# A change to a kernel

A Trainium2 kernel in raw Bass. Each change is traced through the code before it is run; then its result is given, and at the end why.

## The inputs

From the reference program:

~~~python
kernel_name = 'mk_xattn_seq_d1_seqx_r2_aae670'
_drawn_inputs = setup_inputs
def setup_inputs(seed: int=0):
    np.random.seed(seed)
    _w = jnp.asarray
    def _rec_inputs():
        import jax
        import jax.numpy as jnp
        _rk = jax.random.key(seed)
        x = -0.000125 + 0.9999 * jax.random.normal(jax.random.fold_in(_rk, 1), (8, 100, 1024), jnp.float32)
        _lenS = 100 - jax.random.randint(jax.random.fold_in(_rk, 7), (8,), 0, max(1, 100 // 4) + 1, jnp.int32)
        _lenS2 = 722 - jax.random.randint(jax.random.fold_in(_rk, 8), (8,), 0, max(1, 722 // 4) + 1, jnp.int32)
        _ctx_1024P = jax.random.normal(jax.random.fold_in(_rk, 11), (8, 16, 512), jnp.float32)
        _ctx_1024c = jax.random.dirichlet(jax.random.fold_in(_rk, 511), 0.3 * jnp.ones((16,), jnp.float32), (8, 722))
        _ctx_1024t = jnp.einsum('bsk,bkd->bsd', _ctx_1024c, _ctx_1024P)
        _ctx_1024t = _ctx_1024t * jax.lax.rsqrt(jnp.mean(jnp.square(_ctx_1024t)) + 1e-12) * 0.953939
        ctx_1024 = 4.13588e-05 + 0.999923 * (_ctx_1024t + 0.3 * jax.random.normal(jax.random.fold_in(_rk, 611), (8, 722, 512), jnp.float32))
        return (x, ctx_1024)
    x, ctx_1024 = _rec_inputs()
    def _L0_xattn_setup():
        import jax, jax.numpy as jnp
        import numpy as np
        EPS = 1e-06
        def _rmsnorm(x, w):
            var = jnp.mean(jnp.square(x), axis=-1, keepdims=True)
            return x * jax.lax.rsqrt(var + EPS) * w
        key = jax.random.key(seed)
        ks = jax.random.split(key, 6)
        B, N, M = (4, 2048, 1024)
        d_model, memory_dim = (1024, 512)
        hidden_states = jax.random.normal(ks[0], (B, N, d_model), dtype=jnp.float32)
        memory = jax.random.normal(ks[1], (B, M, memory_dim), dtype=jnp.float32)
        W_mem = jax.random.normal(ks[2], (d_model, memory_dim), dtype=jnp.float32) / np.sqrt(memory_dim)
        W_gate = jax.random.normal(ks[3], (d_model, 2 * d_model), dtype=jnp.float32) / np.sqrt(2 * d_model)
        b_gate = jax.random.normal(ks[4], (d_model,), dtype=jnp.float32) * 0.01
        norm_w = jnp.ones((d_model,), dtype=jnp.float32)
        return {'hidden_states': hidden_states, 'memory': memory, 'W_mem': W_mem, 'W_gate': W_gate, 'b_gate': b_gate, 'norm_w': norm_w}
    _L0_xattn_all = _L0_xattn_setup()
    _L0_xattn_in = {k: v for k, v in _L0_xattn_all.items() if k in ('W_mem', 'W_gate', 'b_gate', 'norm_w')}
    del _L0_xattn_all
    return {'x': x, 'ctx_1024': ctx_1024, 'L0_xattn_W_mem': _L0_xattn_in['W_mem'], 'L0_xattn_W_gate': _L0_xattn_in['W_gate'], 'L0_xattn_b_gate': _L0_xattn_in['b_gate'], 'L0_xattn_norm_w': _L0_xattn_in['norm_w']}
def setup_inputs(seed=0):
    import zlib
    import numpy as np
    out = dict(_drawn_inputs(seed))
    spreads = {'L0_xattn_norm_w': (1.0, 0.2)}
    factors = {'L0_xattn_b_gate': 50.344}
    for name, (base, spread) in spreads.items():
        noise = np.random.default_rng([zlib.crc32(name.encode()), seed]).standard_normal(out[name].shape)
        drawn = base * np.exp(spread * noise) if base else spread * noise
        out[name] = jnp.asarray(drawn.astype(out[name].dtype))
    for name, factor in factors.items():
        out[name] = (out[name] * factor).astype(out[name].dtype)
    return out
~~~

## The kernel

This version passes the check below. Parts that the changes do not touch are left out, as marked.

~~~python
from contextlib import ExitStack
import concourse.bass as bass
from concourse import mybir
B, N, D = 8, 100, 1024
M, C = 722, 512
P = 128
R = B * N
H = R // 2
KD, KC = D // P, C // P
MT = M // P
ML = M - MT * P
MH = M // 2
BANK = 512
WB = KD * P
EPS = 1e-6
WARM_UP = 34
NH = H // N
GROUPS = ((0, NH), (NH, NH // 2), (NH + NH // 2, NH // 2))
SP_STORES = ((0, 0, 2), (0, 2, 4), (0, 4, 6), (0, 6, 8), (1, 0, 2), (1, 4, 6), (2, 0, 2), (2, 4, 6))
ACT_STORES = ((1, 2, 4), (1, 6, 8), (2, 2, 4), (2, 6, 8))
J_MEM = 0
J_GX = J_MEM + KD // 2
J_MC = J_GX + KD
J_G2 = J_MC + KD // 2
STEPS = 2 * KD
PARTS = STEPS + 1
def build(nc, xT, ctxT, ctxN, w_mem, w_gate_x, w_mem_t, w_gate_mc, b_gate, norm_w, outT):
    F32, F32R = mybir.dt.float32, mybir.dt.float32r
    ALU, ACT, AX = mybir.AluOpType, mybir.ActivationFunctionType, mybir.AxisListType
    top = ExitStack()
    with top:
        def sb(scope, name, shape, dt=F32):
            return scope.enter_context(nc.sbuf_tensor(name, shape, dt))
        def sem(name):
            return top.enter_context(nc.semaphore(name))
        act_hi = sb(top, "act_hi", [P, KD, R], F32R)
        act_lo = sb(top, "act_lo", [P, KD, R], F32R)
        q_hi = sb(top, "q_hi", [P, KC, R], F32R)
        q_lo = sb(top, "q_lo", [P, KC, R], F32R)
        acc = sb(top, "acc", [P, KD, R])
        w_stage = sb(top, "w_stage", [P, 2, WB])
        w_hi = [sb(top, f"w_hi{i}", [P, WB], F32R) for i in range(2)]
        w_lo = [sb(top, f"w_lo{i}", [P, WB], F32R) for i in range(2)]
        ident = sb(top, "ident", [N, N])
        bias_t = sb(top, "bias_t", [P, KD])
        norm_t = sb(top, "norm_t", [P, KD])
        table_probe = sb(top, "table_probe", [P, 1])
# ... lines 48 to 61 left out
            probs = sb(attn, "probs", [N, M])
# ... lines 63 to 65 left out
        mc = sb(top, "mc", [P, KD, R])
        x_again = sb(top, "x_again", [P, KD, R])
        gate = sb(top, "gate", [P, 2, H])
        square = sb(top, "square", [P, 2, H])
        square_sum = sb(top, "square_sum", [P, 2, H])
        mean_w = sb(top, "mean_w", [P, 1])
        ones = sb(top, "ones", [N, P])
        minus_half = sb(top, "minus_half", [N, B])
        rms = sb(top, "rms", [N, B])
        rms_diag = sb(top, "rms_diag", [N, B, N])
        ps = top.enter_context(nc.psum_tensor("ps", [P, 8 * BANK], F32))
        def bank(i, cols, rows=P, at=0):
            return ps[0:rows, i * BANK + at:i * BANK + at + cols]
        scores = ps[0:N, 0:2 * (BANK + 1)].rearrange("p (h m) -> p h m", h=2)[:, :, 0:MH]
        GXB, PTB, PTB5, PCB = 2, 4, 5, 6
        G2B, MSB, RIB = 4, (6, 2, 1), (7, 3, 0)
# ... lines 82 to 90 left out
        w_hi_done, w_lo_done = sem("w_hi_done"), sem("w_lo_done")
# ... lines 92 to 104 left out
        mc_made = sem("mc_made")
        gate_made = sem("gate_made")
        mean_made = sem("mean_made")
        consts_set, idle_work_set = sem("consts_set"), sem("idle_work_set")
# ... lines 109 to 116 left out
        gate_summed = sem("gate_summed")
        gate_done = sem("gate_done")
        gated, fused = sem("gated"), sem("fused")
        squared, weighted = sem("squared"), sem("weighted")
        summed = sem("summed")
        mean_copied = sem("mean_copied")
        rooted = sem("rooted")
        diag_done = sem("diag_done")
        inv_made = sem("inv_made")
        mean_w_set = sem("mean_w_set")
        out_done = [sem(f"out_done{g}") for g in range(3)]
# ... lines 128 to 130 left out
        wg2_rows = w_gate_mc.rearrange("t p n -> (t p) n")
        out_v = outT.rearrange("(k p) r -> p k r", p=P)
        def store(eng, g, k, k_end):
            b0, n = GROUPS[g]
            rows = slice(b0 * N, (b0 + n) * N)
            eng.wait_ge(out_done[g], k_end)
            eng.dma_start(out_v[:, k:k_end, rows], acc[:, k:k_end, rows]).then_inc(stored, 16)
        block = top.enter_context(nc.Block())
        @block.sync
        def _(sp):
            def load_x(k):
                sp.dma_start(acc[:, k, :], xT[k * P:(k + 1) * P, :]).then_inc(x_in[k], 16)
            def load_w(j, src, slot):
                if not isinstance(j, int) or j >= 2:
                    sp.wait_ge(w_lo_done, j - 1)
                sp.dma_start(w_stage[:, slot, :], src).then_inc(w_in[slot], 16)
# ... lines 147 to 201 left out
            sp.wait_ge(mc_made, 1)
            sp.dma_start(x_again[:, :, :], xT.rearrange("(k p) r -> p k r", p=P)).then_inc(xa_in, 16)
            load_w(J_G2 + 1, w_gate_mc[1], 1)
            with sp.Fori(0, KD // 2 - 1) as i:
                for u in range(2):
                    load_w(J_G2 + 2 + 2 * i + u, wg2_rows[bass.ds((2 * i + u + 2) * P, P), :], u)
            with sp.Fori(0, KD // 2) as i:
                for u in range(2):
                    load_w(J_G2 + KD + 2 * i + u, wg2_rows[bass.ds((2 * i + u) * P, P), :], u)
# ... lines 211 to 214 left out
        def _(pe):
            def three(outs, weight, stream, first, last):
                (wh, wl), done = weight, None
                for wgt, part in ((wh, 0), (wh, 1), (wl, 0)):
                    for h, o in enumerate(outs):
                        done = nc.tensor.matmul(o, wgt, stream[h][part],
                                                start=first and wgt is wh and part == 0,
                                                stop=last and wgt is wl)
                return done
            def w_tile(slot, i):
                return w_hi[slot][:, i * P:(i + 1) * P], w_lo[slot][:, i * P:(i + 1) * P]
# ... lines 226 to 263 left out
            def step(b, slot, cuts):
# ... lines 265 to 288 left out
                for t in range(MT + 1):
                    rows = P if t < MT else ML
                    o = bank(PTB, N, P, t * N) if t < MT else bank(PTB5, N, ML, KC * N)
                    done = nc.tensor.transpose(o, probs[:, t * P:t * P + rows], ident[:, :])
                done.then_inc(probsT_made, 1)
                fill(2)
                pe.wait_ge(pt_lo_done, b + 1)
# ... lines 296 to 305 left out
                for c in range(KC):
                    done = nc.tensor.transpose(bank(PTB5, N, P, c * N), pc[:, c * P:(c + 1) * P],
                                               ident[:, :])
                done.then_inc(pcT_made, 1)
            pe.wait_ge(consts_set, 1)
            pe.wait_ge(q_lo_done, KC)
            step(0, 0, (0, 2, 5, 7, KD))
            CUTS = (0, 0, 4, 7, KD)
# ... lines 314 to 337 left out
            def gate_mc(t, h, slot, first=False, part=slice(0, H), psum=None, between=None):
                if part.start == 0:
                    pe.wait_ge(w_lo_done, J_G2 + 1 + t)
                if not first:
                    pe.wait_ge(gate_summed, t - 1 + (part.start > 0))
                for k in range(KD):
                    if first and slot == 0:
                        pe.wait_ge(mc_lo_done, k + 1)
                    stream = [(act_hi[:, k, h * H + part.start:h * H + part.stop],
                               act_lo[:, k, h * H + part.start:h * H + part.stop])]
                    o = bank(G2B + (slot if psum is None else psum), part.stop - part.start, P, part.start)
                    done = three([o], w_tile(slot, k), stream, k == 0, k == KD - 1)
                    if between is not None and k == between[0]:
                        between[1]()
                done.then_inc(gate_made, 1)
            def mean_square(g, done_sums):
                b0, n = GROUPS[g]
                pe.wait_ge(summed, done_sums)
                for i in range(n):
                    at = (b0 + i) % NH * N
                    done = nc.tensor.matmul(bank(MSB[g], 1, N, i), square_sum[:, b0 // NH, at:at + N],
                                            mean_w[:, :], start=True, stop=True)
                done.then_inc(mean_made, 1)
            def inverse(g):
                b0, n = GROUPS[g]
                pe.wait_ge(diag_done, b0 + n)
                for i in range(n):
                    done = nc.tensor.matmul(bank(RIB[g], N, P, i * N), ones[:, :], rms_diag[:, b0 + i, :],
                                            start=True, stop=True)
                done.then_inc(inv_made, 1)
            gate_mc(0, 0, 0, first=True)
            gate_mc(1, 0, 1, first=True)
            with pe.Fori(1, KD // 2) as i:
                gate_mc(2 * i, 0, 0)
                gate_mc(2 * i + 1, 0, 1)
            gate_mc(KD, 1, 0)
            gate_mc(KD + 1, 1, 1, between=(2, lambda: mean_square(0, KD)))
            gate_mc(KD + 2, 1, 0, between=(2, lambda: inverse(0)))
            gate_mc(KD + 3, 1, 1)
            with pe.Fori(KD // 2 + 2, STEPS // 2 - 1) as i:
                gate_mc(2 * i, 1, 0)
                gate_mc(2 * i + 1, 1, 1)
            gate_mc(STEPS - 2, 1, 0)
            gate_mc(STEPS - 1, 1, 1, part=slice(0, H // 2))
            gate_mc(STEPS - 1, 1, 1, part=slice(H // 2, H), psum=0)
            mean_square(1, STEPS)
            inverse(1)
            mean_square(2, PARTS)
            inverse(2)
        @block.scalar
        def _(act):
            def split_w(j, slot, free=None):
                act.wait_ge(w_in[slot], 8 * (j - slot) + 16)
                if free is not None:
                    act.wait_ge(*free)
                elif not isinstance(j, int) or j >= 2:
                    act.wait_ge(w_used, j - 1)
                nc.scalar.activation(w_hi[slot][:, :], w_stage[:, slot, :], ACT.Copy).then_inc(w_hi_done, 1)
            def split_x(k):
                act.wait_ge(x_in[k], 16)
                nc.scalar.activation(act_hi[:, k, :], acc[:, k, :], ACT.Copy).then_inc(x_hi_done, 1)
# ... lines 399 to 499 left out
            def mc_tile(k, u):
                act.wait_ge(mc_made, k + 1)
                src = ps[:, 2 * u * BANK:(2 * u + 2) * BANK].rearrange("p (h m) -> p h m", h=2)[:, :, 0:H]
                nc.scalar.activation(act_hi[:, bass.ds(k, 1), :].rearrange("p k (h r) -> p (k h) r", h=2), src,
                                     ACT.Copy)
                nc.scalar.activation(mc[:, bass.ds(k, 1), :].rearrange("p k (h r) -> p (k h) r", h=2), src,
                                     ACT.Copy).then_inc(mc_saved, 1)
            def mc_pair(q, slot):
                mc_tile(2 * q, 0)
                mc_tile(2 * q + 1, 1)
                split_w(J_MC + 2 + q, slot, (mc_made, 2 * q + 2))
            with act.Fori(0, KD // 4) as i:
                q = 2 * i
                mc_pair(q, 0)
                mc_pair(q + 1, 1)
            def sigmoid(t, k, slot, part=slice(0, H)):
                act.wait_ge(gate_summed, t + 1)
                nc.scalar.activation(gate[:, slot, part], gate[:, slot, part], ACT.Sigmoid,
                                     bias=bias_t[:, bass.ds(k, 1)]).then_inc(gate_done, 1)
            def finish(t, k, h, slot, part=slice(0, H), between=None):
                act.wait_ge(fused, t + 1)
                if not isinstance(t, int) or t >= 2:
                    act.wait_ge(summed, t - 1)
                rows = acc[:, bass.ds(k, 1), h * H + part.start:h * H + part.stop].rearrange("p k r -> p (k r)")
                nc.scalar.activation(square[:, slot, part], rows, ACT.Square).then_inc(squared, 1)
                if between is not None:
                    between()
                act.wait_ge(squared, t + 1)
                nc.scalar.activation(rows, rows, ACT.Copy, scale=norm_t[:, bass.ds(k, 1)]).then_inc(weighted, 1)
            def gate_step(t, k, h, slot, first=False):
                split_w(J_G2 + 2 + t, slot, (gate_made, t + 1))
                sigmoid(t, k, slot)
                if not first:
                    finish(t - 1, k - 1, h, 1 - slot)
            gate_step(0, 0, 0, 0, first=True)
            gate_step(1, 1, 0, 1)
            with act.Fori(1, KD // 2) as i:
                gate_step(2 * i, 2 * i, 0, 0)
                gate_step(2 * i + 1, 2 * i + 1, 0, 1)
            finish(KD - 1, KD - 1, 0, 1)
            gate_step(KD, 0, 1, 0, first=True)
            gate_step(KD + 1, 1, 1, 1)
            with act.Fori(KD // 2 + 1, STEPS // 2 - 1) as i:
                gate_step(2 * i, 2 * i - KD, 1, 0)
                gate_step(2 * i + 1, 2 * i + 1 - KD, 1, 1)
            finish(STEPS - 3, KD - 3, 1, 1)
            sigmoid(STEPS - 2, KD - 2, 0)
            finish(STEPS - 2, KD - 2, 1, 0,
                   between=lambda: sigmoid(STEPS - 1, KD - 1, 1, slice(0, H // 2)))
            finish(STEPS - 1, KD - 1, 1, 1, slice(0, H // 2),
                   between=lambda: sigmoid(STEPS, KD - 1, 0, slice(H // 2, H)))
            finish(STEPS, KD - 1, 1, 0, slice(H // 2, H))
# ... lines 552 to 554 left out
        def _(dve):
            def minus(out, whole, hi):
                return nc.vector.tensor_tensor(out, whole, hi.bitcast(F32), ALU.subtract)
            def split_w(j, slot):
                dve.wait_ge(w_hi_done, j + 1)
                minus(w_lo[slot][:, :], w_stage[:, slot, :], w_hi[slot][:, :]).then_inc(w_lo_done, 1)
            def split_x(k):
                dve.wait_ge(x_hi_done, k + 1)
                minus(act_lo[:, k, :], acc[:, k, :], act_hi[:, k, :]).then_inc(x_lo_done, 1)
# ... lines 564 to 653 left out
            nc.vector.memset(ones[:, :], 1.0).then_inc(mean_w_set, 1)
            nc.vector.memset(minus_half[:, :], -0.5).then_inc(mean_w_set, 1)
            nc.vector.memset(square_sum[:, :, :], 0.0).then_inc(mean_w_set, 1)
            def mc_tile(k, u):
                dve.wait_ge(mc_saved, k + 1)
                minus(*(a[:, bass.ds(k, 1), :].rearrange("p k r -> p (k r)") for a in (act_lo, mc, act_hi)))\
                    .then_inc(mc_lo_done, 1)
            def mc_pair(q, slot):
                mc_tile(2 * q, 0)
                mc_tile(2 * q + 1, 1)
                split_w(J_MC + 2 + q, slot)
            with dve.Fori(0, KD // 4) as i:
                q = 2 * i
                mc_pair(q, 0)
                mc_pair(q + 1, 1)
            dve.wait_ge(mean_w_set, 4)
            dve.wait_ge(xa_in, 16)
            def sum_squares(t, h, slot, part=slice(0, H)):
                dve.wait_ge(squared, t + 1)
                if not isinstance(t, int) or t > 0:
                    dve.wait_ge(summed, t)
                nc.vector.tensor_tensor(square_sum[:, h, part], square_sum[:, h, part], square[:, slot, part],
                                        ALU.add).then_inc(summed, 1)
            def gate_step(t, k, h, slot, more=True, meanwhile=(), then=(), part=slice(0, H)):
                rows, mc_rows, xa_rows = (
                    a[:, bass.ds(k, 1), h * H + part.start:h * H + part.stop].rearrange("p k r -> p (k r)")
                    for a in (acc, mc, x_again))
                g = gate[:, slot, part]
                dve.wait_ge(gate_made, t + 1)
                nc.vector.tensor_tensor(g, bank(G2B + slot, part.stop - part.start, P, part.start), rows,
                                        ALU.add).then_inc(gate_summed, 1)
                for work in meanwhile:
                    work()
                if more:
                    split_w(J_G2 + 2 + t, slot)
                dve.wait_ge(gate_done, t + 1)
                nc.vector.tensor_tensor(g, g, mc_rows, ALU.mult).then_inc(gated, 1)
                for work in then:
                    work()
                dve.wait_ge(gated, t + 1)
                nc.vector.tensor_tensor(rows, g, xa_rows, ALU.add).then_inc(fused, 1)
            def mean_plus_eps(g):
                b0, n = GROUPS[g]
                dve.wait_ge(mean_made, g + 1)
                nc.vector.tensor_scalar(rms[:, b0:b0 + n], bank(MSB[g], n, N), EPS, None,
                                        ALU.add).then_inc(mean_copied, 1)
            def diagonals(g):
                dve.wait_ge(rooted, g + 1)
                for b in range(GROUPS[g][0], sum(GROUPS[g])):
                    nc.vector.tensor_scalar(rms_diag[:, b, :], ident[:, :], rms[:, b:b + 1], None,
                                            ALU.mult).then_inc(diag_done, 1)
            def output(k, n_tiles, g):
                b0, n = GROUPS[g]
                rows = acc[:, bass.ds(k, n_tiles), b0 * N:(b0 + n) * N]
                inv = bank(RIB[g], n * N).rearrange("p (o r) -> p o r", o=1).to_broadcast([P, n_tiles, n * N])
                nc.vector.tensor_tensor(rows, rows, inv, ALU.mult).then_inc(out_done[g], n_tiles)
            gate_step(0, 0, 0, 0)
            gate_step(1, 1, 0, 1, then=[lambda: sum_squares(0, 0, 0)])
            with dve.Fori(1, KD // 2) as i:
                gate_step(2 * i, 2 * i, 0, 0, then=[lambda: sum_squares(2 * i - 1, 0, 1)])
                gate_step(2 * i + 1, 2 * i + 1, 0, 1, then=[lambda: sum_squares(2 * i, 0, 0)])
            sum_squares(KD - 1, 0, 1)
            gate_step(KD, 0, 1, 0, meanwhile=[lambda: mean_plus_eps(0)])
            gate_step(KD + 1, 1, 1, 1, then=[lambda: sum_squares(KD, 1, 0)])
            dve.wait_ge(weighted, KD)
            dve.wait_ge(inv_made, 1)
            with dve.Fori(KD // 2 + 1, STEPS // 2 - 1) as i:
                gate_step(2 * i, 2 * i - KD, 1, 0, meanwhile=[lambda: output(2 * i - KD - 2, 1, 0)],
                          then=[lambda: sum_squares(2 * i - 1, 1, 1)])
                gate_step(2 * i + 1, 2 * i + 1 - KD, 1, 1, meanwhile=[lambda: output(2 * i - KD - 1, 1, 0)],
                          then=[lambda: sum_squares(2 * i, 1, 0)])
            gate_step(STEPS - 2, KD - 2, 1, 0, False,
                      [lambda: sum_squares(STEPS - 3, 1, 1), lambda: output(KD - 4, 1, 0)])
            gate_step(STEPS - 1, KD - 1, 1, 1, False,
                      [lambda: sum_squares(STEPS - 2, 1, 0)], part=slice(0, H // 2))
            def between():
                output(KD - 2, 1, 0)
                mean_plus_eps(1)
            output(KD - 3, 1, 0)
            sum_squares(STEPS - 1, 1, 1, slice(0, H // 2))
            gate_step(STEPS, KD - 1, 1, 0, False, [between], part=slice(H // 2, H))
            diagonals(1)
            sum_squares(STEPS, 1, 0, slice(H // 2, H))
            output(KD - 1, 1, 0)
            dve.wait_ge(weighted, STEPS)
            dve.wait_ge(inv_made, 2)
            output(0, 2, 1)
            mean_plus_eps(2)
            output(2, 2, 1)
            diagonals(2)
            output(4, 2, 1)
            output(6, 2, 1)
            dve.wait_ge(weighted, PARTS)
            dve.wait_ge(inv_made, 3)
            for k in range(0, KD, 2):
                output(k, 2, 2)
        @block.gpsimd
        def _(pool):
            nc.gpsimd.memset(ident[:, :], 0.0).then_inc(ident_zeroed, 1)
            pool.wait_ge(ident_zeroed, 1)
            nc.gpsimd.affine_select(out=ident[:, :], in_=ident[:, :], compare_op=ALU.not_equal, fill=1.0,
                                    base=0, pattern=[[-1, N]], channel_multiplier=1).then_inc(consts_set, 1)
            for g, (b0, n) in enumerate(GROUPS):
                pool.wait_ge(mean_copied, g + 1)
                nc.gpsimd.tensor_tensor(rms[:, b0:b0 + n], rms[:, b0:b0 + n], minus_half[:, 0:n],
                                        ALU.pow).then_inc(rooted, 1)
                if g == 0:
                    pool.wait_ge(rooted, 1)
                    for b in range(n):
                        nc.gpsimd.tensor_scalar(rms_diag[:, b, :], ident[:, :], rms[:, b:b + 1], None,
                                                ALU.mult).then_inc(diag_done, 1)
def kernel(x, ctx_1024, L0_xattn_W_mem, L0_xattn_W_gate, L0_xattn_b_gate, L0_xattn_norm_w):
# ... lines 766 to 783 left out
    args = [nc.dram_tensor(k, v.shape, mybir.dt.from_np(v.dtype), kind="ExternalInput").ap()
            for k, v in arrays.items()]
    out = nc.dram_tensor("outT", (D, R), mybir.dt.float32, kind="ExternalOutput").ap()
# ... lines 787 to 790 left out
~~~

## The check

Each version is built for the chip and then run in the instruction-level simulator with its race detector on. The run must end, and the outputs must be finite and agree with the reference within bounds. A version can fail by a data race, a semaphore race, a deadlock, NaN or inf, wrong values, a read of memory that it has not written, or a refusal by the build. The simulator fills memory that was never written with NaN and refuses most reads of bytes that still belong to an earlier tile.

## Change 1, to the kernel above

~~~diff
--- before.py
+++ after.py
@@ -14,16 +14,20 @@
 WB = KD * P
 EPS = 1e-6
 WARM_UP = 34
-NH = H // N
-GROUPS = ((0, NH), (NH, NH // 2), (NH + NH // 2, NH // 2))
-SP_STORES = ((0, 0, 2), (0, 2, 4), (0, 4, 6), (0, 6, 8), (1, 0, 2), (1, 4, 6), (2, 0, 2), (2, 4, 6))
-ACT_STORES = ((1, 2, 4), (1, 6, 8), (2, 2, 4), (2, 6, 8))
+PARTS = ((0, 512), (512, 800))
+CHUNKS = ((4, 128), (3, 96))
+SP_STORES = ((0, 0, 2), (0, 2, 4), (0, 4, 6), (0, 6, 8), (1, 0, 2), (1, 4, 6))
+ACT_STORES = ((1, 2, 4), (1, 6, 8))
 J_MEM = 0
 J_GX = J_MEM + KD // 2
 J_MC = J_GX + KD
 J_G2 = J_MC + KD // 2
-STEPS = 2 * KD
-PARTS = STEPS + 1
+BOTH = 3
+STEPS = [(t, g) for t in range(BOTH) for g in range(2)] + [(t, g) for g in range(2) for t in range(BOTH, KD)]
+LAST = len(STEPS) - 1
+W_HOME = (2, 0, 1, 3, 4, 5, 2, 0)
+SPLIT_AT = {0: 2, 2: 3, 4: 4, 6: 5, 7: 6, 8: 7}
+END0 = STEPS.index((KD - 1, 0))
 def build(nc, xT, ctxT, ctxN, w_mem, w_gate_x, w_mem_t, w_gate_mc, b_gate, norm_w, outT):
     F32, F32R = mybir.dt.float32, mybir.dt.float32r
     ALU, ACT, AX = mybir.AluOpType, mybir.ActivationFunctionType, mybir.AxisListType
@@ -41,7 +45,7 @@
         w_stage = sb(top, "w_stage", [P, 2, WB])
         w_hi = [sb(top, f"w_hi{i}", [P, WB], F32R) for i in range(2)]
         w_lo = [sb(top, f"w_lo{i}", [P, WB], F32R) for i in range(2)]
-        ident = sb(top, "ident", [N, N])
+        ident = sb(top, "ident", [P, P])
         bias_t = sb(top, "bias_t", [P, KD])
         norm_t = sb(top, "norm_t", [P, KD])
         table_probe = sb(top, "table_probe", [P, 1])
@@ -65,20 +69,29 @@
             pc = sb(attn, "pc", [N, C])
         mc = sb(top, "mc", [P, KD, R])
         x_again = sb(top, "x_again", [P, KD, R])
-        gate = sb(top, "gate", [P, 2, H])
-        square = sb(top, "square", [P, 2, H])
-        square_sum = sb(top, "square_sum", [P, 2, H])
+        gate = sb(top, "gate", [P, 2, BANK])
+        square = sb(top, "square", [P, 2, BANK])
+        square_sum = sb(top, "square_sum", [P, R])
         mean_w = sb(top, "mean_w", [P, 1])
-        ones = sb(top, "ones", [N, P])
-        minus_half = sb(top, "minus_half", [N, B])
-        rms = sb(top, "rms", [N, B])
-        rms_diag = sb(top, "rms_diag", [N, B, N])
+        eps_t = sb(top, "eps_t", [P, 1])
+        ones = sb(top, "ones", [P, P])
+        minus_half = sb(top, "minus_half", [P, 4])
+        rms = [sb(top, f"rms{g}", [rows, n]) for g, (n, rows) in enumerate(CHUNKS)]
+        rms_diag = [sb(top, f"rms_diag{g}", [rows, n, rows]) for g, (n, rows) in enumerate(CHUNKS)]
+        w_hi.append(sb(top, "w_hi2", [P, WB], F32R))
+        w_lo.append(sb(top, "w_lo2", [P, WB], F32R))
+        q_flat = [a.rearrange("p k r -> p (k r)") for a in (q_hi, q_lo)]
+        for i in range(3):
+            w_hi.append(q_flat[0][:, i * WB:(i + 1) * WB])
+            w_lo.append(q_flat[1][:, i * WB:(i + 1) * WB])
         ps = top.enter_context(nc.psum_tensor("ps", [P, 8 * BANK], F32))
         def bank(i, cols, rows=P, at=0):
             return ps[0:rows, i * BANK + at:i * BANK + at + cols]
         scores = ps[0:N, 0:2 * (BANK + 1)].rearrange("p (h m) -> p h m", h=2)[:, :, 0:MH]
         GXB, PTB, PTB5, PCB = 2, 4, 5, 6
-        G2B, MSB, RIB = 4, (6, 2, 1), (7, 3, 0)
+        G2B, RIB = 4, (7, 0)
+        def mean_at(g, i):
+            return bank(6, 1, P, i) if g == 0 else bank(1 + i, 1, CHUNKS[1][1])
         x_in = [sem(f"x_in{k}") for k in range(KD)]
         x_first_in, w_first_in = sem("x_first_in"), [sem(f"w_first_in{i}") for i in range(2)]
         w_in = [sem(f"w_in{s}") for s in range(2)]
@@ -124,15 +137,14 @@
         diag_done = sem("diag_done")
         inv_made = sem("inv_made")
         mean_w_set = sem("mean_w_set")
-        out_done = [sem(f"out_done{g}") for g in range(3)]
+        out_done = [sem(f"out_done{g}") for g in range(2)]
+        std_set, last_squared = sem("std_set"), sem("last_squared")
         ct_rows = ctxT.rearrange("b c m -> (b c) m")
         cn_rows = ctxN.rearrange("b m c -> (b m) c")
         wgx_rows = w_gate_x.rearrange("t p n -> (t p) n")
-        wg2_rows = w_gate_mc.rearrange("t p n -> (t p) n")
         out_v = outT.rearrange("(k p) r -> p k r", p=P)
         def store(eng, g, k, k_end):
-            b0, n = GROUPS[g]
-            rows = slice(b0 * N, (b0 + n) * N)
+            rows = slice(*PARTS[g])
             eng.wait_ge(out_done[g], k_end)
             eng.dma_start(out_v[:, k:k_end, rows], acc[:, k:k_end, rows]).then_inc(stored, 16)
         block = top.enter_context(nc.Block())
@@ -201,13 +213,8 @@
             load_w(J_G2, w_gate_mc[0], 0)
             sp.wait_ge(mc_made, 1)
             sp.dma_start(x_again[:, :, :], xT.rearrange("(k p) r -> p k r", p=P)).then_inc(xa_in, 16)
-            load_w(J_G2 + 1, w_gate_mc[1], 1)
-            with sp.Fori(0, KD // 2 - 1) as i:
-                for u in range(2):
-                    load_w(J_G2 + 2 + 2 * i + u, wg2_rows[bass.ds((2 * i + u + 2) * P, P), :], u)
-            with sp.Fori(0, KD // 2) as i:
-                for u in range(2):
-                    load_w(J_G2 + KD + 2 * i + u, wg2_rows[bass.ds((2 * i + u) * P, P), :], u)
+            for t in range(1, KD):
+                load_w(J_G2 + t, w_gate_mc[t], t % 2)
             for args in SP_STORES:
                 store(sp, *args)
             sp.wait_ge(stored, 16 * len(SP_STORES + ACT_STORES))
@@ -289,7 +296,7 @@
                 for t in range(MT + 1):
                     rows = P if t < MT else ML
                     o = bank(PTB, N, P, t * N) if t < MT else bank(PTB5, N, ML, KC * N)
-                    done = nc.tensor.transpose(o, probs[:, t * P:t * P + rows], ident[:, :])
+                    done = nc.tensor.transpose(o, probs[:, t * P:t * P + rows], ident[0:N, 0:N])
                 done.then_inc(probsT_made, 1)
                 fill(2)
                 pe.wait_ge(pt_lo_done, b + 1)
@@ -305,7 +312,7 @@
                 pe.wait_ge(pc_scaled, b + 1)
                 for c in range(KC):
                     done = nc.tensor.transpose(bank(PTB5, N, P, c * N), pc[:, c * P:(c + 1) * P],
-                                               ident[:, :])
+                                               ident[0:N, 0:N])
                 done.then_inc(pcT_made, 1)
             pe.wait_ge(consts_set, 1)
             pe.wait_ge(q_lo_done, KC)
@@ -335,64 +342,67 @@
             mc_block(1, 1, True)
             mc_block(2, 0, True)
             mc_block(3, 1, True)
-            def gate_mc(t, h, slot, first=False, part=slice(0, H), psum=None, between=None):
-                if part.start == 0:
-                    pe.wait_ge(w_lo_done, J_G2 + 1 + t)
-                if not first:
-                    pe.wait_ge(gate_summed, t - 1 + (part.start > 0))
+            def gate_mc(n, after=None, work=None):
+                t, g = STEPS[n]
+                r0, r1 = PARTS[g]
+                pe.wait_ge(w_lo_done, J_G2 + 1 + t)
+                if n >= 2:
+                    pe.wait_ge(gate_summed, n - 1)
+                o = bank(G2B + n % 2, r1 - r0)
                 for k in range(KD):
-                    if first and slot == 0:
+                    if n == 0:
                         pe.wait_ge(mc_lo_done, k + 1)
-                    stream = [(act_hi[:, k, h * H + part.start:h * H + part.stop],
-                               act_lo[:, k, h * H + part.start:h * H + part.stop])]
-                    o = bank(G2B + (slot if psum is None else psum), part.stop - part.start, P, part.start)
-                    done = three([o], w_tile(slot, k), stream, k == 0, k == KD - 1)
-                    if between is not None and k == between[0]:
-                        between[1]()
+                    done = three([o], w_tile(W_HOME[t], k), [(act_hi[:, k, r0:r1], act_lo[:, k, r0:r1])],
+                                 k == 0, k == KD - 1)
+                    if k == after:
+                        work()
                 done.then_inc(gate_made, 1)
-            def mean_square(g, done_sums):
-                b0, n = GROUPS[g]
-                pe.wait_ge(summed, done_sums)
+            def mean_0():
+                pe.wait_ge(summed, END0 + 1)
+                for i in range(CHUNKS[0][0]):
+                    done = nc.tensor.matmul(mean_at(0, i), square_sum[:, i * P:(i + 1) * P], mean_w[:, :],
+                                            start=True, stop=True)
+                done.then_inc(mean_made, 1)
+            def mean_1_most():
+                pe.wait_ge(summed, LAST)
+                n, rows = CHUNKS[1]
                 for i in range(n):
-                    at = (b0 + i) % NH * N
-                    done = nc.tensor.matmul(bank(MSB[g], 1, N, i), square_sum[:, b0 // NH, at:at + N],
-                                            mean_w[:, :], start=True, stop=True)
+                    at = PARTS[1][0] + i * rows
+                    nc.tensor.matmul(mean_at(1, i), square_sum[:, at:at + rows], mean_w[:, :],
+                                     start=True, stop=False)
+            def mean_1_rest():
+                pe.wait_ge(last_squared, 1)
+                n, rows = CHUNKS[1]
+                for i in range(n):
+                    done = nc.tensor.matmul(mean_at(1, i), square[:, LAST % 2, i * rows:(i + 1) * rows],
+                                            mean_w[:, :], start=False, stop=True)
                 done.then_inc(mean_made, 1)
             def inverse(g):
-                b0, n = GROUPS[g]
-                pe.wait_ge(diag_done, b0 + n)
+                n, rows = CHUNKS[g]
+                pe.wait_ge(diag_done, CHUNKS[0][0] + g * CHUNKS[1][0])
                 for i in range(n):
-                    done = nc.tensor.matmul(bank(RIB[g], N, P, i * N), ones[:, :], rms_diag[:, b0 + i, :],
+                    done = nc.tensor.matmul(bank(RIB[g], rows, P, i * rows), ones[0:rows, :], rms_diag[g][:, i, :],
                                             start=True, stop=True)
                 done.then_inc(inv_made, 1)
-            gate_mc(0, 0, 0, first=True)
-            gate_mc(1, 0, 1, first=True)
-            with pe.Fori(1, KD // 2) as i:
-                gate_mc(2 * i, 0, 0)
-                gate_mc(2 * i + 1, 0, 1)
-            gate_mc(KD, 1, 0)
-            gate_mc(KD + 1, 1, 1, between=(2, lambda: mean_square(0, KD)))
-            gate_mc(KD + 2, 1, 0, between=(2, lambda: inverse(0)))
-            gate_mc(KD + 3, 1, 1)
-            with pe.Fori(KD // 2 + 2, STEPS // 2 - 1) as i:
-                gate_mc(2 * i, 1, 0)
-                gate_mc(2 * i + 1, 1, 1)
-            gate_mc(STEPS - 2, 1, 0)
-            gate_mc(STEPS - 1, 1, 1, part=slice(0, H // 2))
-            gate_mc(STEPS - 1, 1, 1, part=slice(H // 2, H), psum=0)
-            mean_square(1, STEPS)
+            for n in range(END0 + 2):
+                gate_mc(n)
+            gate_mc(END0 + 2, 4, mean_0)
+            gate_mc(END0 + 3)
+            gate_mc(END0 + 4, 1, lambda: inverse(0))
+            gate_mc(END0 + 5)
+            mean_1_most()
+            mean_1_rest()
             inverse(1)
-            mean_square(2, PARTS)
-            inverse(2)
         @block.scalar
         def _(act):
-            def split_w(j, slot, free=None):
+            def split_w(j, slot, free=None, home=None):
                 act.wait_ge(w_in[slot], 8 * (j - slot) + 16)
                 if free is not None:
                     act.wait_ge(*free)
                 elif not isinstance(j, int) or j >= 2:
                     act.wait_ge(w_used, j - 1)
-                nc.scalar.activation(w_hi[slot][:, :], w_stage[:, slot, :], ACT.Copy).then_inc(w_hi_done, 1)
+                home = slot if home is None else home
+                nc.scalar.activation(w_hi[home][:, :], w_stage[:, slot, :], ACT.Copy).then_inc(w_hi_done, 1)
             def split_x(k):
                 act.wait_ge(x_in[k], 16)
                 nc.scalar.activation(act_hi[:, k, :], acc[:, k, :], ACT.Copy).then_inc(x_hi_done, 1)
@@ -504,60 +514,67 @@
                                      ACT.Copy)
                 nc.scalar.activation(mc[:, bass.ds(k, 1), :].rearrange("p k (h r) -> p (k h) r", h=2), src,
                                      ACT.Copy).then_inc(mc_saved, 1)
-            def mc_pair(q, slot):
+            def split_gate_w(t):
+                if t < 3:
+                    free = (mc_made, (1, 6, KD)[t])
+                elif t < 6:
+                    free = (mc_made, KD)
+                else:
+                    free = (gate_made, 2 * (t - 6) + 2)
+                split_w(J_G2 + t, t % 2, free, W_HOME[t])
+            for q in range(KD // 2):
                 mc_tile(2 * q, 0)
                 mc_tile(2 * q + 1, 1)
-                split_w(J_MC + 2 + q, slot, (mc_made, 2 * q + 2))
-            with act.Fori(0, KD // 4) as i:
-                q = 2 * i
-                mc_pair(q, 0)
-                mc_pair(q + 1, 1)
-            def sigmoid(t, k, slot, part=slice(0, H)):
-                act.wait_ge(gate_summed, t + 1)
-                nc.scalar.activation(gate[:, slot, part], gate[:, slot, part], ACT.Sigmoid,
-                                     bias=bias_t[:, bass.ds(k, 1)]).then_inc(gate_done, 1)
-            def finish(t, k, h, slot, part=slice(0, H), between=None):
-                act.wait_ge(fused, t + 1)
-                if not isinstance(t, int) or t >= 2:
-                    act.wait_ge(summed, t - 1)
-                rows = acc[:, bass.ds(k, 1), h * H + part.start:h * H + part.stop].rearrange("p k r -> p (k r)")
-                nc.scalar.activation(square[:, slot, part], rows, ACT.Square).then_inc(squared, 1)
-                if between is not None:
-                    between()
-                act.wait_ge(squared, t + 1)
-                nc.scalar.activation(rows, rows, ACT.Copy, scale=norm_t[:, bass.ds(k, 1)]).then_inc(weighted, 1)
-            def gate_step(t, k, h, slot, first=False):
-                split_w(J_G2 + 2 + t, slot, (gate_made, t + 1))
-                sigmoid(t, k, slot)
-                if not first:
-                    finish(t - 1, k - 1, h, 1 - slot)
-            gate_step(0, 0, 0, 0, first=True)
-            gate_step(1, 1, 0, 1)
-            with act.Fori(1, KD // 2) as i:
-                gate_step(2 * i, 2 * i, 0, 0)
-                gate_step(2 * i + 1, 2 * i + 1, 0, 1)
-            finish(KD - 1, KD - 1, 0, 1)
-            gate_step(KD, 0, 1, 0, first=True)
-            gate_step(KD + 1, 1, 1, 1)
-            with act.Fori(KD // 2 + 1, STEPS // 2 - 1) as i:
-                gate_step(2 * i, 2 * i - KD, 1, 0)
-                gate_step(2 * i + 1, 2 * i + 1 - KD, 1, 1)
-            finish(STEPS - 3, KD - 3, 1, 1)
-            sigmoid(STEPS - 2, KD - 2, 0)
-            finish(STEPS - 2, KD - 2, 1, 0,
-                   between=lambda: sigmoid(STEPS - 1, KD - 1, 1, slice(0, H // 2)))
-            finish(STEPS - 1, KD - 1, 1, 1, slice(0, H // 2),
-                   between=lambda: sigmoid(STEPS, KD - 1, 0, slice(H // 2, H)))
-            finish(STEPS, KD - 1, 1, 0, slice(H // 2, H))
+                if q < 2:
+                    split_w(J_MC + 2 + q, q, (mc_made, 2 * q + 2))
+                else:
+                    split_gate_w(q - 2)
+            def sigmoid(n):
+                t, g = STEPS[n]
+                act.wait_ge(gate_summed, n + 1)
+                part = gate[:, n % 2, 0:PARTS[g][1] - PARTS[g][0]]
+                nc.scalar.activation(part, part, ACT.Sigmoid, bias=bias_t[:, t:t + 1]).then_inc(gate_done, 1)
+            def weigh(n):
+                t, g = STEPS[n]
+                rows = acc[:, t, slice(*PARTS[g])]
+                nc.scalar.activation(rows, rows, ACT.Copy, scale=norm_t[:, t:t + 1]).then_inc(weighted, 1)
+            def finish(n):
+                t, g = STEPS[n]
+                act.wait_ge(fused, n + 1)
+                if n >= 2:
+                    act.wait_ge(summed, n - 1)
+                nc.scalar.activation(square[:, n % 2, 0:PARTS[g][1] - PARTS[g][0]], acc[:, t, slice(*PARTS[g])],
+                                     ACT.Square).then_inc(squared, 1)
+                act.wait_ge(squared, n + 1)
+                weigh(n)
+            for n in range(LAST + 1):
+                if n in SPLIT_AT:
+                    split_gate_w(SPLIT_AT[n])
+                if n == END0 + 1:
+                    finish(n - 1)
+                    sigmoid(n)
+                else:
+                    sigmoid(n)
+                    if n > 0:
+                        finish(n - 1)
+            act.wait_ge(mean_w_set, 5)
+            nc.scalar.activation(table_probe[:, :], mean_w[:, :], ACT.Sqrt)
+            act.wait_ge(mean_made, 2)
+            n, rows = CHUNKS[1]
+            means = ps[0:rows, BANK:(1 + n) * BANK].rearrange("p (i m) -> p i m", i=n)[:, :, 0]
+            nc.scalar.activation(rms[1][:, :], means, ACT.Sqrt, bias=eps_t[0:rows, :]).then_inc(std_set, 1)
+            act.wait_ge(last_squared, 1)
+            weigh(LAST)
             for args in ACT_STORES:
                 store(act, *args)
         @block.vector
         def _(dve):
             def minus(out, whole, hi):
                 return nc.vector.tensor_tensor(out, whole, hi.bitcast(F32), ALU.subtract)
-            def split_w(j, slot):
+            def split_w(j, slot, home=None):
                 dve.wait_ge(w_hi_done, j + 1)
-                minus(w_lo[slot][:, :], w_stage[:, slot, :], w_hi[slot][:, :]).then_inc(w_lo_done, 1)
+                home = slot if home is None else home
+                minus(w_lo[home][:, :], w_stage[:, slot, :], w_hi[home][:, :]).then_inc(w_lo_done, 1)
             def split_x(k):
                 dve.wait_ge(x_hi_done, k + 1)
                 minus(act_lo[:, k, :], acc[:, k, :], act_hi[:, k, :]).then_inc(x_lo_done, 1)
@@ -653,115 +670,115 @@
             nc.vector.memset(mean_w[:, :], 1.0 / D).then_inc(mean_w_set, 1)
             nc.vector.memset(ones[:, :], 1.0).then_inc(mean_w_set, 1)
             nc.vector.memset(minus_half[:, :], -0.5).then_inc(mean_w_set, 1)
-            nc.vector.memset(square_sum[:, :, :], 0.0).then_inc(mean_w_set, 1)
+            nc.vector.memset(square_sum[:, :], 0.0).then_inc(mean_w_set, 1)
+            nc.vector.memset(eps_t[:, :], EPS).then_inc(mean_w_set, 1)
             def mc_tile(k, u):
                 dve.wait_ge(mc_saved, k + 1)
                 minus(*(a[:, bass.ds(k, 1), :].rearrange("p k r -> p (k r)") for a in (act_lo, mc, act_hi)))\
                     .then_inc(mc_lo_done, 1)
-            def mc_pair(q, slot):
+            def split_gate_w(t):
+                split_w(J_G2 + t, t % 2, W_HOME[t])
+            for q in range(KD // 2):
                 mc_tile(2 * q, 0)
                 mc_tile(2 * q + 1, 1)
-                split_w(J_MC + 2 + q, slot)
-            with dve.Fori(0, KD // 4) as i:
-                q = 2 * i
-                mc_pair(q, 0)
-                mc_pair(q + 1, 1)
-            dve.wait_ge(mean_w_set, 4)
+                if q < 2:
+                    split_w(J_MC + 2 + q, q)
+                else:
+                    split_gate_w(q - 2)
+            dve.wait_ge(mean_w_set, 5)
             dve.wait_ge(xa_in, 16)
-            def sum_squares(t, h, slot, part=slice(0, H)):
-                dve.wait_ge(squared, t + 1)
-                if not isinstance(t, int) or t > 0:
-                    dve.wait_ge(summed, t)
-                nc.vector.tensor_tensor(square_sum[:, h, part], square_sum[:, h, part], square[:, slot, part],
-                                        ALU.add).then_inc(summed, 1)
-            def gate_step(t, k, h, slot, more=True, meanwhile=(), then=(), part=slice(0, H)):
-                rows, mc_rows, xa_rows = (
-                    a[:, bass.ds(k, 1), h * H + part.start:h * H + part.stop].rearrange("p k r -> p (k r)")
-                    for a in (acc, mc, x_again))
-                g = gate[:, slot, part]
-                dve.wait_ge(gate_made, t + 1)
-                nc.vector.tensor_tensor(g, bank(G2B + slot, part.stop - part.start, P, part.start), rows,
+            def sum_squares(n):
+                rows = square_sum[:, slice(*PARTS[STEPS[n][1]])]
+                dve.wait_ge(squared, n + 1)
+                if n > 0:
+                    dve.wait_ge(summed, n)
+                nc.vector.tensor_tensor(rows, rows, square[:, n % 2, 0:rows.shape[1]], ALU.add).then_inc(summed, 1)
+            def gate_sum(n):
+                t, g = STEPS[n]
+                rows = acc[:, t, slice(*PARTS[g])]
+                dve.wait_ge(gate_made, n + 1)
+                nc.vector.tensor_tensor(gate[:, n % 2, 0:rows.shape[1]], bank(G2B + n % 2, rows.shape[1]), rows,
                                         ALU.add).then_inc(gate_summed, 1)
-                for work in meanwhile:
-                    work()
-                if more:
-                    split_w(J_G2 + 2 + t, slot)
-                dve.wait_ge(gate_done, t + 1)
-                nc.vector.tensor_tensor(g, g, mc_rows, ALU.mult).then_inc(gated, 1)
-                for work in then:
-                    work()
-                dve.wait_ge(gated, t + 1)
-                nc.vector.tensor_tensor(rows, g, xa_rows, ALU.add).then_inc(fused, 1)
-            def mean_plus_eps(g):
-                b0, n = GROUPS[g]
-                dve.wait_ge(mean_made, g + 1)
-                nc.vector.tensor_scalar(rms[:, b0:b0 + n], bank(MSB[g], n, N), EPS, None,
-                                        ALU.add).then_inc(mean_copied, 1)
+            def gate_times(n):
+                t, g = STEPS[n]
+                rows = mc[:, t, slice(*PARTS[g])]
+                part = gate[:, n % 2, 0:rows.shape[1]]
+                dve.wait_ge(gate_done, n + 1)
+                nc.vector.tensor_tensor(part, part, rows, ALU.mult).then_inc(gated, 1)
+            def fuse(n):
+                t, g = STEPS[n]
+                rows, xa_rows = (a[:, t, slice(*PARTS[g])] for a in (acc, x_again))
+                dve.wait_ge(gated, n + 1)
+                nc.vector.tensor_tensor(rows, gate[:, n % 2, 0:rows.shape[1]], xa_rows, ALU.add).then_inc(fused, 1)
             def diagonals(g):
-                dve.wait_ge(rooted, g + 1)
-                for b in range(GROUPS[g][0], sum(GROUPS[g])):
-                    nc.vector.tensor_scalar(rms_diag[:, b, :], ident[:, :], rms[:, b:b + 1], None,
+                n, rows = CHUNKS[g]
+                for i in range(n):
+                    nc.vector.tensor_scalar(rms_diag[g][:, i, :], ident[0:rows, 0:rows], rms[g][:, i:i + 1], None,
                                             ALU.mult).then_inc(diag_done, 1)
             def output(k, n_tiles, g):
-                b0, n = GROUPS[g]
-                rows = acc[:, bass.ds(k, n_tiles), b0 * N:(b0 + n) * N]
-                inv = bank(RIB[g], n * N).rearrange("p (o r) -> p o r", o=1).to_broadcast([P, n_tiles, n * N])
+                rows = acc[:, k:k + n_tiles, slice(*PARTS[g])]
+                inv = bank(RIB[g], rows.shape[2]).rearrange("p (o r) -> p o r", o=1).to_broadcast(rows.shape)
                 nc.vector.tensor_tensor(rows, rows, inv, ALU.mult).then_inc(out_done[g], n_tiles)
-            gate_step(0, 0, 0, 0)
-            gate_step(1, 1, 0, 1, then=[lambda: sum_squares(0, 0, 0)])
-            with dve.Fori(1, KD // 2) as i:
-                gate_step(2 * i, 2 * i, 0, 0, then=[lambda: sum_squares(2 * i - 1, 0, 1)])
-                gate_step(2 * i + 1, 2 * i + 1, 0, 1, then=[lambda: sum_squares(2 * i, 0, 0)])
-            sum_squares(KD - 1, 0, 1)
-            gate_step(KD, 0, 1, 0, meanwhile=[lambda: mean_plus_eps(0)])
-            gate_step(KD + 1, 1, 1, 1, then=[lambda: sum_squares(KD, 1, 0)])
-            dve.wait_ge(weighted, KD)
+            for n in range(END0 + 1):
+                gate_sum(n)
+                if n in SPLIT_AT:
+                    split_gate_w(SPLIT_AT[n])
+                gate_times(n)
+                if n > 0:
+                    sum_squares(n - 1)
+                fuse(n)
+            sum_squares(END0)
+            gate_sum(END0 + 1)
+            gate_times(END0 + 1)
+            fuse(END0 + 1)
+            gate_sum(END0 + 2)
+            dve.wait_ge(mean_made, 1)
+            nc.vector.tensor_scalar(rms[0][:, :], bank(6, CHUNKS[0][0]), EPS, None, ALU.add).then_inc(mean_copied, 1)
+            gate_times(END0 + 2)
+            sum_squares(END0 + 1)
+            fuse(END0 + 2)
+            gate_sum(END0 + 3)
+            gate_times(END0 + 3)
+            sum_squares(END0 + 2)
+            fuse(END0 + 3)
+            dve.wait_ge(rooted, 1)
+            diagonals(0)
+            gate_sum(END0 + 4)
+            gate_times(END0 + 4)
+            sum_squares(END0 + 3)
+            fuse(END0 + 4)
+            dve.wait_ge(weighted, END0 + 1)
             dve.wait_ge(inv_made, 1)
-            with dve.Fori(KD // 2 + 1, STEPS // 2 - 1) as i:
-                gate_step(2 * i, 2 * i - KD, 1, 0, meanwhile=[lambda: output(2 * i - KD - 2, 1, 0)],
-                          then=[lambda: sum_squares(2 * i - 1, 1, 1)])
-                gate_step(2 * i + 1, 2 * i + 1 - KD, 1, 1, meanwhile=[lambda: output(2 * i - KD - 1, 1, 0)],
-                          then=[lambda: sum_squares(2 * i, 1, 0)])
-            gate_step(STEPS - 2, KD - 2, 1, 0, False,
-                      [lambda: sum_squares(STEPS - 3, 1, 1), lambda: output(KD - 4, 1, 0)])
-            gate_step(STEPS - 1, KD - 1, 1, 1, False,
-                      [lambda: sum_squares(STEPS - 2, 1, 0)], part=slice(0, H // 2))
-            def between():
-                output(KD - 2, 1, 0)
-                mean_plus_eps(1)
-            output(KD - 3, 1, 0)
-            sum_squares(STEPS - 1, 1, 1, slice(0, H // 2))
-            gate_step(STEPS, KD - 1, 1, 0, False, [between], part=slice(H // 2, H))
+            for k in range(3):
+                output(k, 1, 0)
+            sum_squares(END0 + 4)
+            gate_sum(LAST)
+            output(3, 1, 0)
+            gate_times(LAST)
+            fuse(LAST)
+            dve.wait_ge(fused, LAST + 1)
+            part = acc[:, STEPS[LAST][0], slice(*PARTS[1])]
+            nc.vector.tensor_tensor(square[:, LAST % 2, 0:part.shape[1]], part, part,
+                                    ALU.mult).then_inc(last_squared, 1)
+            output(4, 1, 0)
+            output(5, 1, 0)
+            dve.wait_ge(std_set, 1)
+            nc.vector.reciprocal(rms[1][:, :], rms[1][:, :]).then_inc(rooted, 1)
+            dve.wait_ge(rooted, 2)
             diagonals(1)
-            sum_squares(STEPS, 1, 0, slice(H // 2, H))
-            output(KD - 1, 1, 0)
-            dve.wait_ge(weighted, STEPS)
+            output(6, 2, 0)
+            dve.wait_ge(weighted, LAST + 1)
             dve.wait_ge(inv_made, 2)
-            output(0, 2, 1)
-            mean_plus_eps(2)
-            output(2, 2, 1)
-            diagonals(2)
-            output(4, 2, 1)
-            output(6, 2, 1)
-            dve.wait_ge(weighted, PARTS)
-            dve.wait_ge(inv_made, 3)
             for k in range(0, KD, 2):
-                output(k, 2, 2)
+                output(k, 2, 1)
         @block.gpsimd
         def _(pool):
             nc.gpsimd.memset(ident[:, :], 0.0).then_inc(ident_zeroed, 1)
             pool.wait_ge(ident_zeroed, 1)
             nc.gpsimd.affine_select(out=ident[:, :], in_=ident[:, :], compare_op=ALU.not_equal, fill=1.0,
-                                    base=0, pattern=[[-1, N]], channel_multiplier=1).then_inc(consts_set, 1)
-            for g, (b0, n) in enumerate(GROUPS):
-                pool.wait_ge(mean_copied, g + 1)
-                nc.gpsimd.tensor_tensor(rms[:, b0:b0 + n], rms[:, b0:b0 + n], minus_half[:, 0:n],
-                                        ALU.pow).then_inc(rooted, 1)
-                if g == 0:
-                    pool.wait_ge(rooted, 1)
-                    for b in range(n):
-                        nc.gpsimd.tensor_scalar(rms_diag[:, b, :], ident[:, :], rms[:, b:b + 1], None,
-                                                ALU.mult).then_inc(diag_done, 1)
+                                    base=0, pattern=[[-1, P]], channel_multiplier=1).then_inc(consts_set, 1)
+            pool.wait_ge(mean_copied, 1)
+            nc.gpsimd.tensor_tensor(rms[0][:, :], rms[0][:, :], minus_half[:, :], ALU.pow).then_inc(rooted, 1)
 def kernel(x, ctx_1024, L0_xattn_W_mem, L0_xattn_W_gate, L0_xattn_b_gate, L0_xattn_norm_w):
     import numpy as np
     import concourse.bacc as bacc
~~~

### Trace

1. The hunks in order.
   - Constants: PARTS becomes column ranges (0,512) and (512,800) and STEPS a list of (t, g); CHUNKS, BOTH, LAST, W_HOME, SPLIT_AT and END0 are new; the store lists shrink.
   - `ident` grows to [P,P]; the transposes slice it.
   - `gate` and `square` become 512 wide; `square_sum` is flat; `eps_t`, per-group `rms` and `rms_diag` are new. Weight homes: 2 is a new pair, 3 to 5 are views of `q_hi`/`q_lo`.
   - PSUM: gate in banks 4 and 5, means in 6 and in 1 to 3, inverses in 7 and 0.
   - Semaphores `std_set` and `last_squared` are new; `out_done` has two.
   - SP: seven unrolled loads replace the loops.
   - PE: `gate_mc(n)`, `mean_0`, `mean_1_most`, `mean_1_rest`, `inverse`.
   - ACT: splits with homes, a step loop, `Sqrt`, a late `weigh`.
   - DVE: five memsets and a hand-ordered tail. Pool: one `pow`.

2. Numbers. STEPS has 6 + 10 = 16 entries: 0 to 5 are (0,0),(0,1),(1,0),(1,1),(2,0),(2,1); 6 to 10 are t = 3..7 with g = 0; 11 to 15 are t = 3..7 with g = 1. So END0 = 10 and LAST = 15. J_MC = 12 and J_G2 = 16.

3. Weight homes: is one overwritten while still read? t = 1 goes to home 0 under `(mc_made, 6)`; home 0 last held j = 14, which serves mc tiles 4 and 5. t = 2 goes to home 1 under mc_made 8. t = 3, 4, 5 go into the q views under mc_made 8, and 3 × 1024 = 3072 of 3200 elements fits. t = 6 reuses home 2 under gate_made 2, after steps 0 and 1. t = 7 reuses home 0 under gate_made 4, after steps 2 and 3. Whether q is read by anything after the mc tiles lies in `mc_block`, which is left out; PE work ahead of mc_made 8 is covered by that count.

4. Staging. `load_w(J_G2 + t, w_gate_mc[t], t % 2)` waits for w_lo_done 15 + t, which covers split j - 2 on the same slot. For t = 2, ACT waits for w_in[0] at 8·18 + 16 = 160, ten loads in slot 0 (j = 0, 2, .., 18). That load needs w_lo_done 17, given by DVE at q = 2. SPLIT_AT places t = 2..7 at steps 0, 2, 4, 6, 7, 8 on both engines in the same order. Counts agree.

5. Gate banks. `gate_mc(n)` waits for gate_summed n - 1, so step n - 2 has been read out of bank 4 + n % 2. A width of 512 fp32 is exactly one bank, the matmul limit that the Trainium skill's PSUM page states. Step 0 waits for mc_lo_done 1..8, which also orders the ACT reads of banks 0 to 3 before later PE writes there.

6. Means and inverses. `mean_at(1, i)` uses a separate bank for each i (1, 2, 3), so each `start=True` clears no other open group's bits, and the later `start=False` accumulates on its own partial sum. `mean_0` uses bank 6 columns 0..3, each complete on its own. Inverse 0 writes 4 × 128 = 512 columns of bank 7, inverse 1 writes 3 × 96 = 288 of bank 0. `diag_done` waits are 4 and 7, and the diagonals give 4 and 3. The shapes [96,96] against `ones[0:96, :]` agree.

7. Constants. mean_w_set now has five increments, all from DVE memsets, and both waits ask for 5. `eps_t` is written before ACT's `Sqrt` reads it. `minus_half` reaches Pool through mean_copied, issued after DVE's own wait for 5. `ident` is filled over P columns by `pattern=[[-1, P]]`. These close.

8. Stores. SP has 6 and ACT has 2, so SP waits for 128. Group 0 gets out_done increments 1 (six times) and then 2, total 8; group 1 gets four of 2. All column blocks are covered once.

9. The step cycle between ACT and DVE, first trips. ACT at n does `sigmoid(n)`, which waits for `gate_summed` n + 1, then `finish(n-1)`, which waits for `fused` n and for `summed` n - 2. DVE at n does `gate_sum(n)`, `gate_times(n)`, `sum_squares(n-1)`, `fuse(n)`. At n = 1: gate_sum gives gate_summed 2, sigmoid(1) goes, finish(0) needs fused 1 (given at n = 0) and raises squared to 1, then sum_squares(0) goes. Middle trip n = 5: gate_summed 6, sigmoid(5), finish(4) on fused 5 and summed 3 (sum_squares(2) ran at n = 3), squared 5, sum_squares(4). Both move on.

10. The turn at n = 11. DVE runs `sum_squares(END0)`, waiting for squared 11, before `gate_sum(END0 + 1)`. ACT's special case does `finish(n - 1)` before `sigmoid(n)` there, so finish(10) raises squared to 11 on fused 11 and summed 9. This reversed pair matches.

11. Steps 12 to 14. DVE issues gate_sum(12), the mean, gate_times(12), sum_squares(11), fuse(12); ACT at n = 12 does sigmoid(12) then finish(11). PE's `mean_0` inside gate_mc(12) needs summed 11, already given by sum_squares(10). Step 13 is the same order. Inverse 0 inside gate_mc(14) needs the diagonals that DVE issues after fuse(13), and DVE then waits on gate_made 15. Step 14 gives gate_summed 15, gate_done 15, summed 14 (sum_squares(13)) and fused 15.

12. The last turn: which order does DVE use here? After three outputs the code is `sum_squares(END0 + 4)` and then `gate_sum(LAST)`. `sum_squares(14)` begins with `dve.wait_ge(squared, n + 1)`, that is squared 15. Squared is raised only in `finish`, once per step; finish(0)..finish(13) have run by the end of ACT's n = 14, so it stands at 14. The fifteenth increment is in finish(14), called at ACT's n = 15.

13. Does ACT reach finish(14)? At n = 15 it is not in SPLIT_AT, and 15 is not END0 + 1 = 11, so the `else` branch runs: `sigmoid(15)` first. That waits with `act.wait_ge(gate_summed, n + 1)`, i.e. 16. DVE's gate_sum(0)..gate_sum(14) give 15; the sixteenth is `gate_sum(LAST)`, which stands behind the blocked `sum_squares(14)` in DVE's own stream. Each engine has one instruction stream, so neither can step past its wait.

14. Can another increment open the cycle? `last_squared` is a separate semaphore, and its instruction comes after `fuse(LAST)`. PE's gate_mc(15) needs gate_summed 14 and raises only gate_made. Pool has finished its `pow`. The earlier waits in the same DVE stretch, weighted 11 and inv_made 1, are met by finish(10) and by inverse 0, so DVE does arrive at the blocked line. Then PE sits in `mean_1_most` on summed 15, and SP on out_done[0] at 4.

15. Remaining points, briefly. The per-partition space total cannot be formed because the attention buffers are left out; the visible growth is about 10 KB. The tail after the cycle, with `reciprocal`, `weigh(LAST)` and rooted 2, has consistent counts but is never reached.

16. Weighing. The cycle between squared 15 and gate_summed 16 holds on every schedule, since both counts are exact. A space refusal or an alias with left-out buffers is only possible. The forecast is that the run stops with ACT and DVE waiting on each other at the last step.

Verdict before the run: it deadlocks (chance of passing: 3 in 100).

### Result

The version deadlocked.

~~~text
DeadlockException: Deadlock detected!
simulate(): machine quiescent with 41 timeline(s) still parked — deadlock:
  core 0 I-1597: parked on SemWait { wait: SyncWait { sync_type: semaphore, id: 163, ant_name: Some("summed"), wait_mode: sem_ge_imm, wait_value: Some(15), wait_reg: None }, receive_overhead_ns: 29 }
  core 0 I-2053: parked on SemWait { wait: SyncWait { sync_type: semaphore, id: 157, ant_name: Some("gate_summed"), wait_mode: sem_ge_imm, wait_value: Some(16), wait_reg: None }, receive_overhead_ns: 8 }
  core 0 I-239: parked on SemWait { wait: SyncWait { sync_type: semaphore, id: 169, ant_name: Some("out_done0"), wait_mode: sem_ge_imm, wait_value: Some(4), wait_reg: None }, receive_overhead_ns: 0 }
[cut]
~~~

## Trying a fix

Steps 12 and 13 found it: the message shows ACT parked on `gate_summed` 16 and PE on `summed` 15; DVE's wait is in the cut part. `gate_sum(LAST)` must precede `sum_squares(END0 + 4)`, matching ACT's ordinary order; ACT needs no second exception.

~~~diff
--- before.py
+++ after.py
@@ -752,6 +752,6 @@
             for k in range(3):
                 output(k, 1, 0)
+            gate_sum(LAST)
             sum_squares(END0 + 4)
-            gate_sum(LAST)
             output(3, 1, 0)
             gate_times(LAST)
~~~

`gate_sum(LAST)` needs only `gate_made` 16, so ACT can run `sigmoid(15)` and `finish(14)` and release the sum. Gate slot 1 was last read by `fuse(13)`, which DVE's own wait on `gated` 15 in `fuse(14)` covers, and every total stays the same. The tail with `Sqrt`, the split mean and the reciprocal now runs for the first time; its counts close on paper, but a hidden race or value fault there is the remaining risk. Chance of passing: 90 in 100.

The patched version passed the check.

The run confirms that the new order ends the deadlock and that the tail passes with the patch; the patched version was not run on a chip. The patch cures the fault. "must precede" is too strong: ACT's branch could instead take `finish(n - 1)` before `sigmoid(n)` at LAST, as at END0 + 1. What is given up is that `sum_squares(14)` may no longer run before `gate_made` reaches 16.

## Why change 1 failed

Two in-order streams deadlock when each holds, behind its own wait, the increment that the other waits for. The rule comes from the code. Before the change the turns matched: in the loops both engines put the gate sum and the sigmoid first, and at the final half step DVE's `sum_squares(STEPS - 1, ...)` before the gate sum met ACT's `Square` before `sigmoid(STEPS, ...)`. A chip would hang as well; the Trainium skill's page on debugging hangs names unsatisfiable semaphore waits as a cause.

The trace in hindsight. The forecast was right, and by the real cause. Steps 12 and 13 decided it, and both hold. Step 14 also foretold two of the parked waits in the message, `summed` 15 and `out_done` 4.

Step 3 left the use of `q_hi` in `mc_block` open, and step 15 the space total. The build finished, which settles the space, and the patched version passed with the race detector on, which raised nothing against the views. The tail that step 15 called consistent ran to its end there.

To carry over. Where engines signal each other, above all at a step whose order is written by hand, write out each engine's order of waits and increments. One engine may wait for an increment that another issues behind a wait of its own; the fault is a closed circle, in which each wait needs an increment that stands behind the next wait and nothing else supplies it.
